# A change to a kernel

A Trainium2 kernel in raw Bass. Each change is traced through the code before it is run; then its result is given, and at the end why.

## The inputs

From the reference program:

~~~python
kernel_name = 'mk_perceiver_d2_seqx_r2_5f44da'
~~~

The reference program's inputs, by name, type and shape:

~~~text
x: float32 [1, 256, 512]
ctx_1024: float32 [1, 25088, 512]
L0_xattn_W: float32 [512, 1024]
L0_xattn_b: float32 [512]
L0_attn_Wqkv: float32 [1536, 512]
L0_attn_bqkv: float32 [1536]
L0_attn_Wo: float32 [512, 512]
L0_attn_bo: float32 [512]
L0_ffn_gate_w: float32 [16, 512]
L0_ffn_gate_bias: float32 [16]
L0_ffn_w1: float32 [16, 384, 512]
L0_ffn_w2: float32 [16, 512, 384]
L0_ffn_w3: float32 [16, 384, 512]
L0_ffn_ws1: float32 [384, 512]
L0_ffn_ws2: float32 [512, 384]
L0_ffn_ws3: float32 [384, 512]
L1_xattn_Wq: float32 [512, 512]
L1_xattn_bq: float32 [512]
L1_xattn_Wk: float32 [512, 512]
L1_xattn_bk: float32 [512]
L1_xattn_Wv: float32 [512, 512]
L1_xattn_bv: float32 [512]
L1_xattn_Wo: float32 [512, 512]
L1_xattn_bo: float32 [512]
L1_attn_w_qkv: float32 [512, 1536]
L1_attn_b_qkv: float32 [1536]
L1_attn_w_o: float32 [512, 512]
L1_attn_b_o: float32 [512]
L1_ffn_gate_w: float32 [512, 8]
L1_ffn_gate_b: float32 [8]
L1_ffn_w1: float32 [8, 512, 2048]
L1_ffn_b1: float32 [8, 2048]
L1_ffn_w2: float32 [8, 2048, 512]
L1_ffn_b2: float32 [8, 512]
L1_ffn_ln_g: float32 [512]
L1_ffn_ln_b: float32 [512]
~~~

## The kernel

This version passes the check below. Parts that the changes do not touch are left out, as marked.

~~~python
from contextlib import ExitStack
import numpy as np
import concourse.bass as bass
from concourse import mybir
P = 128
F32 = mybir.dt.float32
F32R = mybir.dt.float32r
ALU = mybir.AluOpType
ACT = mybir.ActivationFunctionType
AX = mybir.AxisListType
D = 512
NC = 4
NCTX = 25088
GT = 256
NG = NCTX // GT
NT = NCTX // P
NCH = 4 * NT
NST = (NG - 2) // 3
NPAIR = NG // 2
CW = 2 * GT
H = 16
SCALE = float(1.0 / np.sqrt(np.float32(32.0)))
NEG = -1.0e30
C_L0Q, C_L0K, C_L1XQ, C_L1XK, C_L1AQ, C_L1AK = 0, 4, 8, 12, 16, 20
R_L0X, R_L0V, R_L0O, R_XV, R_XO, R_AV, R_AO = range(7)
BSLOT = [0, 1, 2, 3, 0, 1, 2]
NPC = 32
LATE_V = {753: [(128, 0)], 755: [(128, 1)], 757: [(128, 2)], 761: [(129, 0)], 763: [(129, 1)], 765: [(129, 2)], 767: [(130, 0)], 768: [(130, 1)], 769: [(130, 2)], 771: [(131, 0)], 773: [(131, 1)], 775: [(131, 2)]}
TURN_BANK = (4, 5, 0, 1)
TURN_ACT = (0, 1, 9, 11, 13, 15)
AHEAD = 2
V_FIRST = 9
K_PLAN = [((0, 1, 2), (3, 4)), ((5, 6), ()), ((7, 8), (9, 10, 11)), ((), ())]
V_PLAN = [([], []), ([(0, (0, 1))], [(0, (2, 3))]), ([], []), ([(1, (0, 1))], [(1, (2, 3))])]
MIX = 6
RING = 8
PASSES = ((0, 0), (0, 1), (1, 0))
UP_PASSES = ((0, 0), (1, 0), (0, 1))
SEMAPHORES = """
d_x d_bc d_wkv d_bi0 d_bi1 d_bi2 d_bi3 d_c0 d_c1 d_c2 d_c3 d_v0 d_v1 d_v2 d_v3 d_v4 d_v5 d_vkept
d_l0x d_wa d_wao d_f0 d_f1 d_g0 d_raw0 d_raw1 d_raw2 d_wx d_wo d_s0 d_s1 d_q d_u0 d_u1 d_u2 d_u3 d_wl
d_p0 d_p1 d_p2 d_ln d_b2 d_b1 d_out
dve_seq pool_seq const ln_var ln_rstd ln_xn turned xt_dve xt_act
# ... lines 44 to 50 stand in the diff
    def __init__(self, sem):
        self.sem, self.n = sem, 0
    def up(self, by=1):
        self.n += by
        return by
class Waits:
    def __init__(self, e, sems):
        self.e, self.sems, self.passed = e, sems, {}
    def wait_ge(self, name, value):
        if self.passed.get(name, 0) < value:
            self.passed[name] = value
            self.e.wait_ge(self.sems[name], value)
KEPT = range(2 * NST - 15, 2 * NST - 6)
LAST_Q = NST - 1
def ring_place(r):
    return r if r < KEPT.start else r - len(KEPT)
def cs_place(q):
    return 3 if q == LAST_Q else q % 3
def pair_v(n):
    return [2 * q + j for q in range(NST) for j in range(2) if (3 * q + 2) // 2 == n]
def v_tile(n):
    return 6 * (n // 4) + n % 4
# ... lines 73 to 79 stand in the diff
    j, c = LAST_ORDER[k - LAST]
    return NT - 4 + j, c
def v_free(t):
    return 16 * (t // 4 - 2) + 12 + t % 4 + 1
def d_v(t):
    return f"d_u{t % 2 + 2 * (t // 6 % 2)}", 16 * (t // 12 + 1)
def due_k(k):
    u = (k + AHEAD) // 4 + 4
    return u if u < 2 * NG else None
def due_v(k, step):
    if k in LATE_V:
        return [(n, part, range(NC)) for n, part in LATE_V[k]] if step else []
    m = V_FIRST + 2 * ((k + AHEAD) // 4)
    return [((m + z) // 3, (m + z) % 3, cs) for z, cs in V_PLAN[(k + AHEAD) % 4][step] if (m + z) // 3 < 128]
def v_ends(k):
    return [n for step in range(2) for n, part, cs in due_v(k, step) if part == 2 and cs[-1] == NC - 1]
def turned_by(u, n):
    if n in TURN_ACT:
        return "turn_act", len(TURN_ACT) * u + TURN_ACT.index(n) + 1
    return "turn_dve", (16 - len(TURN_ACT)) * u + sum(m not in TURN_ACT for m in range(n + 1))
def lo0(x, m):
    return ("f0_plo", m + 1) if x == 0 and m < 2 else ("f0_lo", 3 * x + m - 1)
def lo1(n, h):
    return ("f1_plo", 2 * h + 2) if n == 0 else ("f1_lo", 4 * (n - 1) + 2 * h + 2)
def build(nc, a):
    ctx = ExitStack()
    with ctx:
        def sb(name, shape, dt=F32, over=None):
            return (over or ctx).enter_context(nc.sbuf_tensor(name, shape, dt))
        X = sb("X", [P, 2, D])
        XT = sb("XT", [P, NC, 256])
        BI = sb("BI", [P, 4, D])
# ... lines 112 to 119 left out
        half = sb("half", [P, 2])
        bq = sb("bq", [P, 2, NC])
        small = sb("small", [P, 1024])
        PB = ctx.enter_context(nc.psum_tensor("PB", [P, 8, 512], F32))
        vscr = nc.dram_tensor("v_scr", (2 * NST, P, D), F32, kind="Internal").ap()
        def bank(b, o=0, n=512):
            return PB[:, b, o:o + n]
# ... lines 127 to 147 left out
        OT = sb("OT", [P, NC, 256], over=late)
        WO = sb("WO", [P, NC, D], over=late)
# ... lines 150 to 177 left out
        S = {name: ctx.enter_context(nc.semaphore(name)) for name in SEMAPHORES}
# ... lines 179 to 183 left out
        sums = small[:, 0:4 * NG]
# ... lines 185 to 225 left out
        def k_done(g, part):
            return (("k_hi", "k_lo")[part], 2 * g + 2) if g < 2 else (("kr_hi", "kr_lo")[part], (1, 2)[part] * (2 * (g - 2) + 2))
# ... lines 228 to 241 left out
        def sync_program(e):
# ... lines 243 to 261 left out
            e.dma_start(X[:, :, :], a["x"]).then_inc(S["d_x"], 16)
# ... lines 263 to 301 left out
            def load_ctx(g):
                if g >= 3:
                    w.wait_ge("ctx_lo", g - 2)
# ... lines 305 to 315 left out
            def stack_k(g):
                if g >= 2:
                    w.wait_ge("s_mm", 16 * (g - 2) + 16)
# ... lines 319 to 325 left out
            def fetch_v(t):
                if t >= 8:
                    w.wait_ge("vs", v_free(t))
# ... lines 329 to 331 left out
            w.wait_ge("q_split", 1)
# ... lines 333 to 337 left out
            for k in range(NCH):
                g = k // 8
                if k % 16 == 4:
                    for t in range(k // 4 + 3, k // 4 + 7):
                        if t < NT and not v_count(t):
                            fetch_v(t)
                if k % 8 == 7 and g + 2 < NG:
                    stack_k(g + 2)
                if k % 8 == 5 and g + 7 < NG:
                    load_ctx(g + 7)
            def load_piece(n):
                if n >= 3:
                    w.wait_ge(*lo1(n - 3, 1))
                e.dma_start(RW[:, n % 3, :], a["l1f"][n]).then_inc(S[f"d_p{n % 3}"], 16)
            w.wait_ge("d_s1", 256 * NPAIR)
            e.dma_start(WO[:, :, :], a["l1x"][:, 2048:4096].rearrange("p (c n) -> p c n", c=NC)).then_inc(S["d_wo"], 16)
            w.wait_ge("vp_mm", v_count(NT - 1))
            e.dma_start(WL, a["l1a"]).then_inc(S["d_wl"], 16)
            load_piece(0)
            w.wait_ge("av_mm", 4)
            load_piece(1)
            e.dma_start(LN[:, :, :], a["lngb"].unsqueeze(0).to_broadcast([P, 2, D])).then_inc(S["d_ln"], 16)
            e.dma_start(b2, a["b2"]).then_inc(S["d_b2"], 16)
            e.dma_start(MS[:, 512:680], a["l1g"]).then_inc(S["d_b1"], 16)
            w.wait_ge("ao_mm", 4)
            load_piece(2)
            for n in range(3, NPC):
                load_piece(n)
            for i in range(2):
                w.wait_ge("y_out", i + 1)
                e.dma_start(a["out"][:, i, :], X[:, i, :]).then_inc(S["d_out"], 16)
            w.wait_ge("d_out", 32)
        def tensor_program(e):
            w = Waits(e, S)
# ... lines 372 to 381 stand in the diff
                                        xns[u][:, i, 128 * c:128 * c + 128], ident[:, :])
                        if i and c % 2:
                            m.then_inc(S["turned"], 1)
            def wait_xt(u):
                if u != 2 and u != 5:
                    w.wait_ge("xt_dve", (1, 2, 0, 3, 5)[u])
                w.wait_ge("xt_act", (1, 2, 4, 5, 7, 9)[u])
            def early_v(r, parts):
                q, j = r // 2, 128 * (r % 2)
                w.wait_ge("early_hi", q + 1)
                if r >= 3:
                    w.wait_ge("early_out", r - 2)
                for z in parts:
                    xh, wh = PASSES[z]
                    if wh:
                        w.wait_ge("wv_dve", 3)
                        w.wait_ge("wv_pool", 1)
                    if xh:
                        w.wait_ge("early_lo", q + 1)
                    for c in range(NC):
                        w.wait_ge("wkv_hi", c + 1)
                        m = e.matmul(bank(5 + r % 3), CS[:, cs_place(q), xh, c, j:j + 128], WKV[:, 2 + wh, c, :],
                                     start=(z == 0 and c == 0), stop=(z == 2 and c == 3))
                    if z == 2:
                        m.then_inc(S["early_mm"], 1)
            for n in range(NPAIR):
                for r in pair_v(n):
                    if r // 2 < LAST_Q:
                        early_v(r, range(3))
                if n == 8:
                    turn_x(0)
            wait_xt(0)
            w.wait_ge("d_l0x", 16)
            for i in range(2):
                for c in range(NC):
                    m = e.matmul(bank(2 + i), XT[:, c, 128 * i:128 * i + 128], w0[:, 0, c, :],
                                 start=(c == 0), stop=(c == NC - 1))
                m.then_inc(S["p1_mm"], 1)
            w.wait_ge("mean_rhs", 1)
            for c in range(NC):
                m = e.matmul(bank(4), SBC[:, c, :], w0[:, 1, c, :], start=(c == 0), stop=(c == NC - 1))
            m.then_inc(S["mean_mm"], 1)
            early_v(2 * LAST_Q, range(3))
# ... lines 425 to 435 stand in the diff
                    z = 2 * c + qk
                    if z >= 2:
                        w.wait_ge("qk_out", 8 * u + z - 1)
                    elif u == 0:
                        w.wait_ge("early_out", 2 * LAST_Q + 1)
                    o = 512 * qk + 128 * c
                    for k in range(NC):
                        m = e.matmul(bank(6 + qk, 0, 256), A.wq[:, k, o:o + 128], XT[:, k, :],
                                     start=(k == 0), stop=(k == NC - 1))
                    m.then_inc(S["qk_mm"], 1)
                def values(i):
                    w.wait_ge("qk_out", 8 * u + 7 + i)
                    for c in range(NC):
                        m = e.matmul(bank(6 + i), XT[:, c, 128 * i:128 * i + 128], A.wq[:, c, 1024:1536],
                                     start=(c == 0), stop=(c == NC - 1))
                    m.then_inc(S["av_mm"], 1)
                def scores(c):
                    w.wait_ge("qk_out", 8 * u + 2 * c + 2)
                    if c:
                        w.wait_ge("sc_max", 3 * (4 * u + c - 1) + 1)
                    for i in range(2):
                        z0, nz = A.rng[i][0], len(A.rng[i])
                        j0 = A.blocks[z0][1]
                        for s in range(4):
                            r = slice(32 * s, 32 * s + 32)
                            m = e.matmul(bank(s, 128 * z0, 128 * nz), A.QT[r, c, 128 * i:128 * i + 128],
                                         A.KT[r, c, 128 * j0:128 * (j0 + nz)], start=True, stop=True)
                    m.then_inc(S["sc_mm"], 1)
                def turn(c, heads=range(4)):
                    for s in heads:
                        n = 4 * c + s
# ... lines 467 to 475 left out
                def mix(c):
                    for s in range(4):
                        w.wait_ge(*turned_by(u, 4 * c + s))
                    w.wait_ge("av_out", 2 * u + 2)
                    if c >= 2:
                        w.wait_ge("amix_out", 4 * u + c - 1)
                    for z, (i, j) in enumerate(A.blocks):
                        for s in range(4):
                            h = 4 * c + s
                            m = e.matmul(
                                PB[32 * s:32 * s + 32, 6 + c % 2, 128 * i:128 * i + 128],
                                A.V[:, j, 32 * h:32 * h + 32], A.PT[c % 2][:, s, 128 * z:128 * z + 128],
                                start=(z == A.rng[i][0]), stop=(z == A.rng[i][-1]), skip_group_check=True)
                    m.then_inc(S["amix_mm"], 1)
# ... lines 490 to 498 left out
                project(0, 0)
                project(0, 1)
                project(1, 0)
                scores(0)
                for c in range(1, NC):
                    project(c, 1)
                    if c + 1 < NC:
                        project(c + 1, 0)
                    else:
                        values(0)
                    scores(c)
# ... lines 510 to 513 left out
                mix(0)
                mix(1)
# ... lines 516 to 518 left out
                mix(2)
                project_out(1, 0)
                mix(3)
# ... lines 522 to 527 left out
            turn_x(2, 6, (0, 10))
            idle_products(2, 5)
# ... lines 530 to 575 left out
            def project_k(u, kb=4, steps=range(3 * NC)):
                q, ch = u // 4, u % 4
                w.wait_ge("ctx_lo", 2 * q + 2)
                for n in steps:
                    z, c = n // NC, n % NC
                    wh, xh = PASSES[z]
                    m = e.matmul(bank(kb), WKV[:, wh, c, 128 * ch:128 * ch + 128], CTX[:, q % 2, xh, c, :],
                                 start=(n == 0), stop=(n == 3 * NC - 1))
                    if n == 3 * NC - 1:
                        m.then_inc(S["kp_mm"], 1)
            def project_v(n, part, cs=range(NC)):
                t = v_tile(n)
                q, j = t // 4, 128 * (t % 4)
                if part == 0 and cs[0] == 0:
                    w.wait_ge("ctx_lo", t // 2 + 1)
                    if n == 1:
                        w.wait_ge("k_lo", 2)
                    elif n == 2:
                        w.wait_ge("k_lo", 3)
                    elif n:
                        w.wait_ge("v_out", n if n > 3 else 1)
                xh, wh = PASSES[part]
                for c in cs:
                    m = e.matmul(bank(VBANK.get(n, 5)), CTX[:, q % 2, xh, c, j:j + 128], WKV[:, 2 + wh, c, :],
                                 start=(part == 0 and c == 0), stop=(part == 2 and c == 3))
                if part == 2 and cs[-1] == NC - 1:
                    m.then_inc(S["vp_mm"], 1)
            def scores(k, half):
                t, c = chunk(k)
                g, j = 2 * (t // 4) + c // 2, 128 * (t % 4)
                w.wait_ge(f"d_s{g % 2}", 256 * (g // 2 + 1))
                if k >= 2:
                    w.wait_ge("s_exp", 2 * (k - 2) + half + 1)
                for s in (2 * half, 2 * half + 1):
                    m = e.matmul(bank(2 * (k % 2) + half, 256 * (s % 2), 256), STK[:, g % 2, s, c % 2, j:j + 128],
                                 QS[:, s, c, :], start=True, stop=True)
                m.then_inc(S["s_mm"], 1)
            def mix(k):
# ... lines 614 to 619 stand in the diff
                        VS[:, b, 32 * s:32 * s + 32], EE[:, b, s, :],
                        start=(t == 0 and c % 2 == 0), stop=(t == NT - 1), skip_group_check=True)
                m.then_inc(S["mix_mm"], 1)
            for u in range(2):
                project_k(u, KBANK[u])
            turn_x(3)
            wait_xt(3)
            w.wait_ge("d_wx", 16)
            for c4 in range(NC):
                for c in range(NC):
                    m = e.matmul(bank(2 + c4, 0, 256), wqx[:, c, 128 * c4:128 * c4 + 128], XT[:, c, :],
                                 start=(c == 0), stop=(c == NC - 1))
                m.then_inc(S["q_mm"], 1)
            w.wait_ge("k_lo", 1)
            project_k(2, KBANK[2])
            w.wait_ge("q_out", 2)
            project_k(3, KBANK[3])
            w.wait_ge("q_split", 1)
            for m in range(V_FIRST):
                project_v(m // 3, m % 3)
            w.wait_ge("k_lo", 4)
            def project(k, step):
                u, steps = due_k(k), K_PLAN[(k + AHEAD) % 4][step]
                if u and steps:
                    if steps[0] == 0 and u > 4:
                        w.wait_ge("kr_out", u - 4)
                    project_k(u, steps=steps)
                for v in due_v(k, step):
                    project_v(*v)
            for k in range(-AHEAD, 0):
# ... lines 650 to 656 stand in the diff
                    scores(k, 1)
                project(k, 0)
                if last:
                    project(k, 1)
                if not first:
                    scores(k, 1)
                if not last:
                    project(k, 1)
# ... lines 665 to 683 stand in the diff
            def up1(n):
                pc, f = n // 4, n % 4
                w.wait_ge("f1_hi", 4 * pc + 2)
                w.wait_ge("f1_xs", 1)
                w.wait_ge("f1_xs_act", 1)
                if n >= 4:
                    w.wait_ge("f1_gelu", n - 3)
                for z, (wh, xh) in enumerate(UP_PASSES):
                    if wh:
                        w.wait_ge(*lo1(pc, 0))
                    if xh:
                        w.wait_ge("f1_xs", 3)
                    w1 = WS1[pc % 2][:, 0, wh, :].rearrange("p (c n) -> p c n", c=NC)
                    for c in range(NC):
                        m = e.matmul(bank(n % 4, 0, 256), w1[:, c, 128 * f:128 * f + 128], XS1[:, xh, c, :],
                                     start=(z == 0 and c == 0), stop=(z == 2 and c == 3))
                m.then_inc(S["f1_up"], 1)
            def down1(n, i):
                pc, f = n // 4, n % 4
                x, fc = n // 16, n % 16
                w.wait_ge("f1_hlo", n + 1)
                w.wait_ge(*lo1(pc, 1))
                if fc == 0 and x == 1:
                    w.wait_ge("b2_out", 2)
                if fc == 0 and x >= 2:
                    w.wait_ge("f1_acc", 2 * (x - 2) + i + 1)
                for z, (hh, wh) in enumerate(PASSES):
                    w2 = WS1[pc % 2][:, 1, wh, :].rearrange("p (f n) -> p f n", f=4)
                    m = e.matmul(bank(4 + 2 * (x % 2) + i), HS1[:, n % 4, hh, 128 * i:128 * i + 128], w2[:, f, :],
                                 start=(fc == 0 and z == 0), stop=(fc == 15 and z == 2))
                if i:
                    m.then_inc(S["f1_dn"], 1)
# ... lines 716 to 743 left out
        def scalar_program(e):
            w = Waits(e, S)
            def move_xt(u):
                w.wait_ge("turned", 2 * u + 2)
                e.activation(XT[:, 2:4, :], bank(1).rearrange("p (c i) -> p c i", c=2), ACT.Copy).then_inc(S["xt_act"], 1)
            w.wait_ge("d_wkv", 16)
            for c in range(NC):
                z = slice(512 * c, 512 * c + 512)
                e.activation(WKV[:, 2, c, :], wraw[:, z], ACT.Copy).then_inc(S["wkv_hi"], 1)
            for n in range(NPAIR):
                for r in pair_v(n)[0:2:2]:
# ... lines 755 to 760 left out
                    e.activation(CS[:, cs_place(q), 0].rearrange("p c j -> p (c j)"), src, ACT.Copy).then_inc(S["early_hi"], 1)
                if n in (12, 15, 18, 21):
# ... lines 763 to 766 left out
                    e.activation(WKV[:, 0, c, :], wraw[:, z], ACT.Copy).then_inc(S["wkv_hi"], 1)
# ... lines 768 to 773 left out
            def split0(x, m):
# ... lines 775 to 780 left out
                e.activation(WS[:, r, m, 0, :], WF[:, r, m, :], ACT.Copy).then_inc(S["f0_hi"], 1)
            def attention(A):
# ... lines 783 to 800 left out
                def turned_out(n):
# ... lines 802 to 804 left out
                    e.activation(A.PT[n // 4 % 2][:, n % 4, :], bank(TURN_BANK[n % 4], 0, A.W), ACT.Copy).then_inc(S["turn_act"], 1)
# ... lines 806 to 829 left out
            def take_xt(u, XS_, name):
                w.wait_ge("turned", 2 * u + 2)
                e.activation(XS_[:, 0, 2:4, :], bank(7).rearrange("p (c i) -> p c i", c=2), ACT.Copy).then_inc(S[name + "_act"], 1)
                for b in (1, 0):
                    if b == 0:
                        w.wait_ge(name, 2)
                    e.activation(XT[:, 2 * b:2 * b + 2, :], bank(6 + b).rearrange("p (c i) -> p c i", c=2),
                                 ACT.Copy).then_inc(S["xt_act"], 1)
# ... lines 838 to 843 left out
            attention(attn[0])
            w.wait_ge("amix_mm", 4)
            split0(0, 2)
            take_xt(2, XS, "f0_xs")
            for x in range(17):
                for k in range(3):
                    silu(3 * x + k)
                    if x == 0 and k == 2:
                        w.wait_ge("gate_mm", 1)
                        e.activation(sc0, bank(3, 0, 32), ACT.Sigmoid).then_inc(S["gate_sig"], 1)
                    if x + 1 < 17:
                        split0(x + 1, k)
            def k_hi(u):
                w.wait_ge("kp_mm", u + 1)
                e.activation(KHL[:, u // 2, 0, u % 2, :], bank(KBANK[u]), ACT.Identity,
                             bias=BC[:, C_L1XK + u:C_L1XK + u + 1]).then_inc(S["k_hi"], 1)
            def exps(k, half):
                b = k % RING
                w.wait_ge("s_max", 2 * k + half + 1)
                if k >= RING:
                    w.wait_ge("mix_mm", k - RING + 1)
                for s in (2 * half, 2 * half + 1):
                    m = e.activation(EE[:, b, s, :], bank(2 * (k % 2) + half, 256 * (s % 2), 256), ACT.Exp,
                                     bias=nm[:, b, s:s + 1], accum_out=su[:, b, s:s + 1])
                m.then_inc(S["s_exp"], 1)
            for u in range(2):
                k_hi(u)
            move_xt(3)
            for u in range(2, 4):
                k_hi(u)
                w.wait_ge("q_split", 1)
                stack_q(e, 3, ((0, 1), (2, 3))[u - 2])
# ... lines 876 to 883 stand in the diff
                if n >= 2:
                    w.wait_ge("f1_dn" if h else "f1_up", 4 * (n - 2) + 4)
                for p in range(2):
                    z = slice(1024 * p, 1024 * p + 1024)
                    e.activation(WS1[n % 2][:, h, 0, z], src[:, z], ACT.Copy).then_inc(S["f1_hi"], 1)
            def gelu(n):
                w.wait_ge("f1_up", n + 1)
                if n >= 4:
                    w.wait_ge("f1_hlo", n - 3)
                e.activation(HF1[:, n % 4, :], bank(n % 4, 0, 256), ACT.Gelu,
                             bias=b1[:, n:n + 1]).then_inc(S["f1_gelu"], 1)
            split1(0, 0)
            split1(0, 1)
            w.wait_ge("turned", 2 * 4 + 2)
            d, s, o = XT[:, 2:4, :], bank(1).rearrange("p (c i) -> p c i", c=2), attn[1].roll
            e.activation(d[:, :, 0:256 - o], s[:, :, o:256], ACT.Copy).then_inc(S["xt_act"], 1)
            e.activation(d[:, :, 256 - o:256], s[:, :, 0:o], ACT.Copy).then_inc(S["xt_act"], 1)
            attention(attn[1])
            take_xt(5, XS1, "f1_xs")
            w.wait_ge("d_b1", 16)
            for n in range(128):
                gelu(n)
                if n == 2:
                    w.wait_ge("g1_sub", 1)
                    e.activation(t81, t81, ACT.Exp).then_inc(S["g1_exp"], 1)
                if n // 4 + 1 < NPC and n % 4 in (1, 2):
                    split1(n // 4 + 1, n % 4 - 1)
        def vector_program(e):
            w = Waits(e, S)
            seq = Tally(S["dve_seq"])
            def moments(src, i):
                e.bn_stats(st[:, i, :], src[:, i, :]).then_inc(seq.sem, seq.up())
# ... lines 916 to 918 left out
                e.tensor_scalar(rstd[:, i:i + 1], mv[:, i, 1:2], 1e-5, None, ALU.add).then_inc(S["ln_var"], 1)
            def normalised(u, i):
                w.wait_ge("ln_rstd", 2 * u + i + 1)
                e.tensor_scalar(xns[u][:, i, :], X[:, i, :], mv[:, i, 0:1], rstd[:, i:i + 1],
# ... lines 923 to 932 left out
            def early_out(r):
# ... lines 934 to 937 left out
                e.tensor_tensor(v_place(r), bank(5 + r % 3), BI[:, BSLOT[R_XV], :], ALU.add).then_inc(S["early_out"], 1)
            for n in range(NPAIR):
                w.wait_ge(f"d_c{n % 4}", 16 * (n // 4 + 1))
                e.tensor_reduce(
                    sums[:, 8 * n:8 * n + 8], AR[:, 2048 * (n % 4):2048 * (n % 4) + 2048].rearrange("p (g f) -> p g f", f=GT),
                    axis=AX.X, op=ALU.add).then_inc(S["sums"], 1)
# ... lines 944 to 946 left out
                if n == 4:
                    w.wait_ge("d_x", 16)
                    for i in range(2):
                        moments(X, i)
# ... lines 951 to 956 left out
            e.tensor_reduce(csum, sums.rearrange("p (g c) -> p c g", c=NC), axis=AX.X, op=ALU.add).then_inc(seq.sem, seq.up())
# ... lines 958 to 961 left out
            for i in range(2):
                e.tensor_tensor(X[:, i, :], X[:, i, :], BI[:, 0, :], ALU.add).then_inc(S["x_bias"], 1)
            for i in range(2):
                w.wait_ge("p1_mm", i + 1)
                w.wait_ge("x_bias", i + 1)
                e.tensor_tensor(X[:, i, :], X[:, i, :], bank(2 + i), ALU.add).then_inc(seq.sem, seq.up())
            e.wait_ge(seq.sem, seq.n)
            w.wait_ge("mean_mm", 1)
            for i in range(2):
                e.tensor_tensor(X[:, i, :], X[:, i, :], bank(4), ALU.add).then_inc(S["x_mean"], 1)
                w.wait_ge("x_mean", i + 1)
                moments(X, i)
# ... lines 974 to 976 left out
            def attention(A):
# ... lines 978 to 987 left out
                def values_out(i):
                    w.wait_ge("av_mm", 2 * u + i + 1)
                    e.tensor_tensor(A.V[:, i, :], bank(6 + i), BI[:, BSLOT[A.rv], :], ALU.add).then_inc(S["av_out"], 1)
                def maxima(c):
                    n = 4 * u + c
                    w.wait_ge("sc_mm", n + 1)
                    e.tensor_tensor(A.SM[:, c], PB[:, 0:4, 0:A.W], A.mask[:, 0:A.W].unsqueeze(1).to_broadcast([P, 4, A.W]),
                                    ALU.add).then_inc(S["sc_max"], 1)
                    w.wait_ge("sc_max", 3 * n + 1)
                    for i in range(2):
                        z0, nz = A.rng[i][0], len(A.rng[i])
                        e.tensor_reduce(nm_a[:, c, :, i], A.SM[:, c, :, 128 * z0:128 * (z0 + nz)],
                                        axis=AX.X, op=ALU.max, negate=True).then_inc(S["sc_max"], 1)
# ... lines 1001 to 1022 left out
                for i in range(2):
                    e.tensor_tensor(X[:, i, :], X[:, i, :], BI[:, BSLOT[A.ro], :], ALU.add).then_inc(S["x_abias"], 1)
# ... lines 1025 to 1039 left out
                for i in range(2):
                    w.wait_ge("ao_mm", 2 * u + i + 1)
                    e.tensor_tensor(X[:, i, :], X[:, i, :], bank(2 + i), ALU.add).then_inc(S["x_attn"], 1)
                    w.wait_ge("x_attn", 2 * u + i + 1)
                    moments(X, i)
                    normalised(2 + 3 * u, i)
            attention(attn[0])
            def ranks(dst, v, E, n):
# ... lines 1048 to 1058 left out
                e.tensor_tensor(g, g, t, ALU.add).then_inc(seq.sem, seq.up())
                e.wait_ge(seq.sem, seq.n)
                e.tensor_reduce(dst.rearrange("p (g a) -> p g a", g=n), g, axis=AX.X, op=ALU.add).then_inc(seq.sem, seq.up())
# ... lines 1062 to 1086 left out
            def add0(x, i):
# ... lines 1088 to 1090 left out
                e.scalar_tensor_tensor(
                    out=X[:, i, :], in0=bank(4 + 2 * (x % 2) + i), scalar=comb0[:, i, x:x + 1] if x < 16 else 1.0,
                    in1=X[:, i, :], op0=ALU.mult, op1=ALU.add).then_inc(S["f0_acc"], 1)
# ... lines 1094 to 1098 left out
            def groups_ranked():
                w.wait_ge("gate_sig", 1)
                w.wait_ge("d_g0", 16)
                e.tensor_tensor(v3, s3, gb0.unsqueeze(1).to_broadcast([P, 2, 16]), ALU.add).then_inc(seq.sem, seq.up())
# ... lines 1103 to 1108 left out
                e.tensor_reduce(gs, t4, axis=AX.X, op=ALU.add).then_inc(seq.sem, seq.up())
            def groups_kept():
# ... lines 1111 to 1115 left out
                e.tensor_scalar(t4, gmb, -1.0, 1.0e30, ALU.add, ALU.mult).then_inc(seq.sem, seq.up())
                e.wait_ge(seq.sem, seq.n)
                e.tensor_tensor(v, v, t16, ALU.add).then_inc(seq.sem, seq.up())
            def experts_ranked(i):
                ranks(rk[:, 16 * i:16 * i + 16], v[:, 16 * i:16 * i + 16], 16, 1)
            def combined():
# ... lines 1122 to 1126 left out
                e.tensor_reduce(t1, t3, axis=AX.X, op=ALU.add).then_inc(seq.sem, seq.up())
                e.wait_ge(seq.sem, seq.n)
                e.tensor_scalar(t1, t1, 1e-20, None, ALU.add).then_inc(seq.sem, seq.up())
# ... lines 1130 to 1134 left out
            def split_hi(g, parts=range(2)):
                w.wait_ge(f"d_raw{g % 3}", 16 * (g // 3 + 1))
                if g >= 4:
                    w.wait_ge("kp_mm", 4 * (g // 2 - 2) + 4)
                    if v_count(2 * (g - 4) + 1):
                        w.wait_ge("vp_mm", v_count(2 * (g - 4) + 1))
                z = slice(GT * (g % 2), GT * (g % 2) + GT)
                for p in parts:
                    e.tensor_copy(CTX[:, g // 2 % 2, 0, 2 * p:2 * p + 2, z],
                                  RAW[:, g % 3, 512 * p:512 * p + 512].rearrange("p (c j) -> p c j", c=2)).then_inc(S["ctx_hi"], 1)
            def split_lo(g):
                w.wait_ge("ctx_hi", 2 * g + 2)
                z = slice(GT * (g % 2), GT * (g % 2) + GT)
                e.tensor_tensor(CTX[:, g // 2 % 2, 1, :, z], RAW[:, g % 3, :].rearrange("p (c j) -> p c j", c=NC),
                                CTX[:, g // 2 % 2, 0, :, z].bitcast(F32), ALU.subtract).then_inc(S["ctx_lo"], 1)
# ... lines 1150 to 1173 left out
                        for i in range(2):
                            add0(1, i)
                    if x >= 3 and k:
                        add0(x - 1, k - 1)
                    if x + 1 < 17:
                        split0(x + 1, k)
                    elif k < 2:
                        (split_hi, split_lo)[k](0)
            def k_lo(u):
                w.wait_ge("k_hi", u + 1)
                e.scalar_tensor_tensor(
                    out=KHL[:, u // 2, 1, u % 2, :], in0=bank(KBANK[u]), scalar=BC[:, C_L1XK + u:C_L1XK + u + 1],
                    in1=KHL[:, u // 2, 0, u % 2, :].bitcast(F32), op0=ALU.add, op1=ALU.subtract).then_inc(S["k_lo"], 1)
            def k_raw(u):
                n, ch = u - 4, u % 4
                w.wait_ge("kp_mm", u + 1)
                if n >= 2:
                    w.wait_ge("kr_lo", 2 * (n - 1))
                e.tensor_scalar(KR[:, n % 2, :], bank(4), BC[:, C_L1XK + ch:C_L1XK + ch + 1], None,
                                ALU.add).then_inc(S["kr_out"], 1)
            def v_out(n):
                t = v_tile(n)
                w.wait_ge("vp_mm", n + 1)
                if t >= 8:
                    w.wait_ge("vs", v_free(t))
                e.tensor_tensor(V[:, t % 8, :], bank(VBANK.get(n, 5)), BI[:, BSLOT[R_XV], :], ALU.add).then_inc(S["v_out"], 1)
            def maxima(k, half):
                w.wait_ge("s_mm", 2 * k + half + 1)
                e.tensor_reduce(
                    nm[:, k % RING, 2 * half:2 * half + 2], bank(2 * (k % 2) + half).rearrange("p (s i) -> p s i", s=2),
                    axis=AX.X, op=ALU.max, negate=True).then_inc(S["s_max"], 1)
# ... lines 1205 to 1210 stand in the diff
                add0(16, i)
                if i:
                    normalised(3, 0)
                w.wait_ge("f0_acc", 33 + i)
                moments(X, i)
            normalised(3, 1)
            for u in range(2):
                k_lo(u)
            move_xt(3)
            split_hi(2)
            for c4 in range(NC):
                w.wait_ge("q_mm", c4 + 1)
                e.tensor_scalar(qf[:, 256 * c4:256 * c4 + 256], bank(2 + c4, 0, 256),
                                BC[:, C_L1XQ + c4:C_L1XQ + c4 + 1], SCALE, ALU.add, ALU.mult).then_inc(S["q_out"], 1)
            hl = [QHL[:, h].rearrange("p c j -> p (c j)") for h in range(2)]
            w.wait_ge("q_out", NC)
            e.tensor_copy(hl[0], qf).then_inc(seq.sem, seq.up())
            e.wait_ge(seq.sem, seq.n)
            e.tensor_tensor(hl[1], qf, hl[0].bitcast(F32), ALU.subtract).then_inc(S["q_split"], 1)
            for u in range(2, 4):
                k_lo(u)
            split_hi(3)
            for n in range(3):
                v_out(n)
            split_hi(4, (0,))
            for k in range(NCH):
                if (k + AHEAD) % 4 == 3 and due_k(k):
                    k_raw(due_k(k))
                for n in v_ends(k - 1):
                    v_out(n)
                maxima(k, 0)
# ... lines 1242 to 1259 stand in the diff
                normalised(4, i)
            attention(attn[1])
            split_xt(5, XS1, "f1_xs")
            def split1(n, h):
                src = RW[:, n % 3, 2048 * h:2048 * h + 2048]
                for p in range(2):
                    z = slice(1024 * p, 1024 * p + 1024)
                    w.wait_ge("f1_hi", 4 * n + 2 * h + p + 1)
                    e.tensor_tensor(WS1[n % 2][:, h, 1, z], src[:, z], WS1[n % 2][:, h, 0, z].bitcast(F32),
                                    ALU.subtract).then_inc(S["f1_lo"], 1)
            def hidden1(n):
                w.wait_ge("f1_gelu", n + 1)
                if n >= 4:
                    w.wait_ge("f1_dn", n - 3)
                e.tensor_copy(HS1[:, n % 4, 0, :], HF1[:, n % 4, :]).then_inc(S["f1_hhi"], 1)
            def add1(x, i):
                if x == 7 and i == 0:
                    w.wait_ge("f1_half", 1)
                else:
                    w.wait_ge("f1_dn", 16 * x + 16)
                w.wait_ge("f1_acc" if x else "b2_out", 2 * (x - 1) + i + 1 if x else 2)
                e.scalar_tensor_tensor(
                    out=ACC[:, i, :], in0=bank(4 + 2 * (x % 2) + i), scalar=comb1[:, i, x:x + 1], in1=ACC[:, i, :],
                    op0=ALU.mult, op1=ALU.add).then_inc(S["f1_acc"], 1)
            mxv, sv = small[:, 160:162], small[:, 162:164]
            l3, t3, b3 = (z.rearrange("p (i n) -> p i n", i=2) for z in (lg1, t81, bank(7, 0, 16)))
            def logits_less_max():
                w.wait_ge("g1_mm", 1)
                w.wait_ge("d_b1", 16)
                e.tensor_tensor(l3, b3, gbb.unsqueeze(1).to_broadcast([P, 2, 8]), ALU.add).then_inc(seq.sem, seq.up())
                e.wait_ge(seq.sem, seq.n)
                e.tensor_scalar(lg1, lg1, 1.0 / 0.9, None, ALU.mult).then_inc(seq.sem, seq.up())
                e.wait_ge(seq.sem, seq.n)
                e.tensor_reduce(mxv, l3, axis=AX.X, op=ALU.max).then_inc(seq.sem, seq.up())
                e.wait_ge(seq.sem, seq.n)
                e.tensor_tensor(t3, l3, mxv.unsqueeze(2).to_broadcast([P, 2, 8]), ALU.subtract).then_inc(S["g1_sub"], 1)
            def kept_and_combined():
# ... lines 1297 to 1302 left out
                e.tensor_reduce(sv, t3, axis=AX.X, op=ALU.add).then_inc(seq.sem, seq.up())
# ... lines 1304 to 1307 left out
            for n in range(128):
# ... lines 1309 to 1322 left out
                if n == 11:
                    w.wait_ge("d_ln", 16)
                    for i in range(2):
                        e.tensor_tensor(X[:, i, :], X[:, i, :], lnb, ALU.add).then_inc(S["x_lnb"], 1)
# ... lines 1327 to 1331 left out
            def y(i):
# ... lines 1333 to 1337 left out
                e.scalar_tensor_tensor(out=X[:, i, :], in0=ACC[:, i, :], scalar=rstd[:, i:i + 1], in1=X[:, i, :],
                                       op0=ALU.mult, op1=ALU.add).then_inc(S["y_out"], 1)
# ... lines 1340 to 1345 left out
        def gpsimd_program(e):
# ... lines 1347 to 1351 left out
            chained(e.memset(half[:, :], -0.5))
# ... lines 1353 to 1371 left out
            def rstd_of(u, i):
                w.wait_ge("ln_var", 2 * u + i + 1)
                e.tensor_tensor(rstd[:, i:i + 1], rstd[:, i:i + 1], half[:, i:i + 1], ALU.pow).then_inc(S["ln_rstd"], 1)
# ... lines 1375 to 1428 left out
            def split_lo(g, parts):
                for c in parts:
                    w.wait_ge("ctx_hi", 2 * g + c // 2 + 1)
# ... lines 1432 to 1434 left out
                    if c == NC - 1:
                        m.then_inc(S["ctx_lo"], 1)
            def scale_v(k):
                b = k % RING
                t, c = chunk(k)
                w.wait_ge("s_rcp", k + 1)
                if v_count(t):
                    w.wait_ge("v_out", v_count(t))
                else:
                    w.wait_ge(*d_v(t))
                e.tensor_tensor(
                    VS[:, b, :].rearrange("p (s d) -> p s d", s=4),
                    V[:, t % 8, 128 * c:128 * c + 128].rearrange("p (s d) -> p s d", s=4),
                    rc[:, b, :].unsqueeze(2).to_broadcast([P, 4, 32]), ALU.mult).then_inc(S["vs"], 1)
            def k_high(u):
                n, g, ch = u - 4, u // 2, u % 2
                w.wait_ge("kr_out", n + 1)
                if ch == 0:
                    w.wait_ge(f"d_s{g % 2}", 256 * (g // 2))
                e.tensor_copy(KHL[:, g % 2, 0, ch, :], KR[:, n % 2, :]).then_inc(S["kr_hi"], 1)
            def k_low(u, half):
                n, g, ch = u - 4, u // 2, u % 2
                z = slice(GT * half, GT * half + GT)
                w.wait_ge("kr_hi", n + 1)
                e.tensor_tensor(KHL[:, g % 2, 1, ch, z], KR[:, n % 2, z], KHL[:, g % 2, 0, ch, z].bitcast(F32),
                                ALU.subtract).then_inc(S["kr_lo"], 1)
            split_lo(2, range(NC))
            split_lo(3, range(NC))
            for k in range(NCH):
# ... lines 1464 to 1472 left out
                if (k + AHEAD) % 8 in (2, 3, 4, 5) and (k + AHEAD) // 8 + 4 < NG:
                    split_lo((k + AHEAD) // 8 + 4, ((2, 3, 4, 5).index((k + AHEAD) % 8),))
            scale_v(NCH - 1)
# ... lines 1476 to 1511 left out
def layout(inp):
# ... lines 1513 to 1521 left out
    ctx = f["ctx_1024"].reshape(NG, GT, NC, P).transpose(0, 3, 2, 1).reshape(NG, P, NC * GT)
# ... lines 1523 to 1565 left out
~~~

## The check

Each version is built for the chip and then run in the instruction-level simulator with its race detector on. The run must end, and the outputs must be finite and agree with the reference within bounds. A version can fail by a data race, a semaphore race, a deadlock, NaN or inf, wrong values, a read of memory that it has not written, or a refusal by the build. The simulator fills memory that was never written with NaN and refuses most reads of bytes that still belong to an earlier tile. The race detector takes semaphore waits and drains, with what follows from them, as order. Queue order serves between TensorE's matmuls and transposes, except in the row-tile case below; on another engine it does not order a compute instruction's write after an earlier compute instruction's read, whatever the distance. It also counts as data races, when nothing orders them, two engines on one PSUM bank and 32-partition quadrant, reads included; two matmuls from different row tiles of one tiling mode into one bank and quadrant; and two Pool instructions in which different Q7 cores both read or both write the same 16 partitions, the cores being counted from each operand's start partition. A wait on an engine's compute instruction covers its earlier compute instructions. Most reads of SBUF or PSUM bytes last written under another tensor's name are refused, padding included.

## Change 1, to the kernel above

~~~diff
--- before.py
+++ after.py
@@ -44,7 +44,7 @@
 wkv_hi wv_dve wv_pool wk_pool sums early_hi early_lo early_mm early_out p1_mm x_bias mean_rhs mean_mm x_mean
 bq_scaled qk_mm qk_out av_mm av_out x_abias sc_mm sc_max sc_exp sc_rcp scaled turn_mm turn_dve turn_act amix_mm amix_out ao_mm x_attn
 f0_xs f0_xs_act f0_hi f0_lo f0_plo f0_up f0_silu f0_mul f0_hhi f0_hlo f0_dn f0_acc gate_mm gate_sig gate_comb
-ctx_hi ctx_lo kp_mm k_hi k_lo kr_out kr_hi kr_lo q_mm q_out q_split vp_mm v_out s_mm s_max s_exp s_rcp vs mix_mm ot_dve ot_act xo_mm x_xo x_xbias
+ctx_hi ctx_lo kp_mm k_hi k_lo kr_out kr_hi kr_lo q_mm q_out q_split vp_mm v_out s_mm s_max s_exp s_rcp vs mix_mm ot xo_mm x_xo x_xbias
 f1_xs f1_xs_act f1_hi f1_lo f1_plo f1_up f1_gelu f1_hhi f1_hlo f1_dn f1_acc g1_mm g1_sub g1_exp g1_comb g1_turn g1_pt b2_mm b2_out f1_half x_lnb y_out
 """.split()
 class Tally:
@@ -73,7 +73,10 @@
 def v_count(t):
     return 4 * (t // 6) + t % 6 + 1 if t % 6 < 4 else 0
 LAST = NCH - 16
-LAST_ORDER = [(j, c) for half in range(2) for j in range(3) for c in (2 * half, 2 * half + 1)] + [(3, c) for c in range(NC)]
+LAST_ORDER = [(j, c) for c in range(3) for j in range(3)] + [(3, c) for c in range(3)] + [(j, 3) for j in range(4)]
+TAIL = NCH - 10
+HEADS_OUT = ((0, 2), (2, 3), (3, 4))
+HEADS_DONE = [LAST + LAST_ORDER.index((3, c1 - 1)) + 1 for c0, c1 in HEADS_OUT]
 def chunk(k):
     if k < LAST:
         return 4 * (k // 16) + k % 4, k % 16 // 4
@@ -372,10 +375,10 @@
             def idle_products(n, b):
                 for _ in range(n):
                     e.matmul(bank(b, 0, 128), ident[:, :], ident[:, :], start=True, stop=True)
-            def turn_x(u, b=0, idle=(0, 0)):
+            def turn_x(u, b=0, idle=(0, 0), ib=5):
                 w.wait_ge("const", 1)
                 for i in range(2):
-                    idle_products(idle[i], 5)
+                    idle_products(idle[i], ib)
                     w.wait_ge("ln_xn", 2 * u + i + 1)
                     for c in range(NC):
                         m = e.transpose(bank(b + c // 2, 256 * (c % 2) + 128 * i, 128),
@@ -425,11 +428,11 @@
             early_v(2 * LAST_Q + 1, range(2))
             def attention(A):
                 u = A.u
-                turn_x(1 + 3 * u, 0, (9 * u, 0))
+                turn_x(1 + 3 * u, 0, (9 * u, 0), 3)
                 if u == 0:
                     early_v(2 * LAST_Q + 1, (2,))
                 else:
-                    idle_products(2, 5)
+                    idle_products(2, 3)
                 wait_xt(1 + 3 * u)
                 w.wait_ge(A.d_w, 16)
                 def project(c, qk):
@@ -614,6 +617,8 @@
                 t, c = chunk(k)
                 b = k % RING
                 w.wait_ge("vs", k + 1)
+                if k >= HEADS_DONE[1]:
+                    w.wait_ge("ot", 2)
                 for s in range(4):
                     m = e.matmul(
                         PB[32 * s:32 * s + 32, 6 + c // 2, 256 * (c % 2):256 * (c % 2) + 256],
@@ -650,7 +655,15 @@
                 for step in range(2):
                     project(k, step)
             w.wait_ge("d_q", 256)
-            for k in range(NCH):
+            def project_heads(c, i):
+                w.wait_ge("ot", max(c, 1))
+                w.wait_ge("d_wo", 16)
+                w.wait_ge("kr_out", 2 * NG - 4)
+                w.wait_ge("v_out", v_count(NT - 1))
+                m = e.matmul(bank(4 + i), OT[:, c, 128 * i:128 * i + 128], WO[:, c, :], start=(c == 0), stop=(c == NC - 1))
+                if c == NC - 1:
+                    m.then_inc(S["xo_mm"], 1)
+            for k in range(TAIL):
                 first, last = k % MIX == 0, k % MIX == MIX - 1
                 scores(k, 0)
                 if first:
@@ -665,19 +678,23 @@
                 if k % MIX == MIX - 1:
                     for n in range(max(k - MIX - 1, 0), k - 1):
                         mix(n)
-            for n in range(NCH - NCH % MIX - 2, NCH):
+            for k in range(TAIL, NCH):
+                scores(k, 0)
+                project(k, 0)
+                if k == NCH - 1:
+                    project_heads(1, 0)
+                scores(k, 1)
+                project(k, 1)
+                mix(k - 2)
+                if k in (NCH - 3, NCH - 2):
+                    project_heads(0, k - NCH + 3)
+            project_heads(1, 1)
+            for i in range(2):
+                project_heads(2, i)
+            for n in (NCH - 2, NCH - 1):
                 mix(n)
-            w.wait_ge("ot_dve", 1)
-            w.wait_ge("d_wo", 16)
-            for i in range(2):
-                for c in range(2):
-                    e.matmul(bank(2 + i), OT[:, c, 128 * i:128 * i + 128], WO[:, c, :], start=(c == 0), stop=False)
-            w.wait_ge("ot_act", 1)
-            for i in range(2):
-                for c in range(2, NC):
-                    m = e.matmul(bank(2 + i), OT[:, c, 128 * i:128 * i + 128], WO[:, c, :],
-                                 start=False, stop=(c == NC - 1))
-                m.then_inc(S["xo_mm"], 1)
+            for i in range(2):
+                project_heads(3, i)
             attention(attn[1])
             turn_x(5, 6, (0, 10))
             idle_products(2, 5)
@@ -876,8 +893,6 @@
             for k in range(NCH):
                 exps(k, 0)
                 exps(k, 1)
-            w.wait_ge("mix_mm", NCH)
-            e.activation(OT[:, 2:4, :].rearrange("p c i -> p (c i)"), bank(7), ACT.Copy).then_inc(S["ot_act"], 1)
             def split1(n, h):
                 src = RW[:, n % 3, 2048 * h:2048 * h + 2048]
                 w.wait_ge(f"d_p{n % 3}", 16 * (n // 3 + 1))
@@ -1205,6 +1220,11 @@
             def reciprocals(k):
                 w.wait_ge("s_exp", 2 * k + 2)
                 e.reciprocal(rc[:, k % RING, :], su[:, k % RING, :]).then_inc(S["s_rcp"], 1)
+            def heads_out(n):
+                c0, c1 = HEADS_OUT[n]
+                w.wait_ge("mix_mm", HEADS_DONE[n])
+                e.tensor_copy(OT[:, c0:c1, :].rearrange("p c i -> p (c i)"),
+                              bank(6 + c0 // 2, 256 * (c0 % 2), 256 * (c1 - c0))).then_inc(S["ot"], 1)
             split_hi(1)
             split_lo(1)
             for i in range(2):
@@ -1242,18 +1262,19 @@
                 maxima(k, 1)
                 if k >= 1:
                     reciprocals(k - 1)
+                if k in (NCH - 4, NCH - 3):
+                    heads_out(k - NCH + 4)
                 if k in (8, 9):
                     w.wait_ge("d_bi0", 32)
                     e.tensor_tensor(X[:, k - 8, :], X[:, k - 8, :], BI[:, BSLOT[R_XO], :], ALU.add).then_inc(S["x_xbias"], 1)
                 if (k + AHEAD) % 8 in (0, 4) and (k + AHEAD) // 8 + 4 < NG:
                     split_hi((k + AHEAD) // 8 + 4, ((0, 4).index((k + AHEAD) % 8),))
             reciprocals(NCH - 1)
-            w.wait_ge("mix_mm", NCH - 2)
-            e.tensor_copy(OT[:, 0:2, :].rearrange("p c i -> p (c i)"), bank(6)).then_inc(S["ot_dve"], 1)
+            heads_out(2)
             w.wait_ge("x_xbias", 2)
             for i in range(2):
                 w.wait_ge("xo_mm", i + 1)
-                e.tensor_tensor(X[:, i, :], X[:, i, :], bank(2 + i), ALU.add).then_inc(S["x_xo"], 1)
+                e.tensor_tensor(X[:, i, :], X[:, i, :], bank(4 + i), ALU.add).then_inc(S["x_xo"], 1)
                 w.wait_ge("x_xo", i + 1)
                 moments(X, i)
             for i in range(2):
~~~

### Trace

1. Hunks in order.
- Semaphore list: `ot_dve ot_act` become `ot`.
- `LAST_ORDER` is reordered; `TAIL`, `HEADS_OUT` and `HEADS_DONE` are added.
- `turn_x` gains `ib=5`; `attention` passes bank 3 for its idle products.
- Tensor `mix` gains a wait on `ot` 2 for k >= `HEADS_DONE[1]`.
- `project_heads` writes banks 4 and 5 from OT and WO.
- The main loop stops at TAIL, and a tail loop mixes one chunk per trip. The old projection into banks 2 and 3 goes.
- Scalar loses its `mix_mm` NCH wait and its OT copy.
- Vector gains `heads_out`, and the X add reads `bank(4 + i)`.

2. Constants. NG=98, NT=196, NCH=784, LAST=768, TAIL=774=129*6. The new order has 9+3+4=16 entries, each (j,c) once: 768-770 c=0, 771-773 c=1, 774-776 c=2, 777-779 tile j=3 with c=0,1,2, and 780-783 c=3. `HEADS_DONE` is (3,1) at index 10, giving 779; (3,2) at 11, giving 780; (3,3) at 15, giving 784.

3. Is every chunk mixed once? At k=773 the main loop mixes 766..771. Tail k=774 mixes 772, k=783 mixes 781, and the last loop mixes 782 and 783. No gap and no repeat.

4. Does V arrive for the earlier tiles? Tile 193 is first used at 769, and v 129 ends at k=765. Tile 194 is used at 770: its part 2 is in `project(769, 1)`, and Vector runs `v_out(130)` at k=770. `scale_v(770)` needs `s_rcp` 771, produced in Vector's trip 771, and `v_out` 131. Tile 195 is used at 777; `project(775, 1)` still occurs in the tail, and `v_out(131)` comes at Vector k=776. The bank 5 order for n=131 is `v_out` 131, set before. The V slot for 195 needs `vs` 752, which concerns chunks before LAST. Supply holds.

5. Do the stacked keys hold? `g` is 96 for c 0,1 and 97 for c 2,3. First use of 97 is k=774, waiting `d_s1` 256*49. `stack_k(97)` waits `s_mm` 1536, meaning chunks 0..767. Chunks 777 and 778 return to g=96, slot 0, which no later stack overwrites because g=98 does not exist.

6. Can the waits close a ring? Vector k=780 runs both maxima and `reciprocals(779)`, then `heads_out(0)` on `mix_mm` 779. Tensor issues `mix(778)` at k=780 after both score halves; it needs `vs` 779, from `reciprocals(778)` in Vector trip 779. Vector k=781: `heads_out(1)` needs 780, `mix(779)` at Tensor k=781, whose `vs` 780 rests on `reciprocals(779)`, already issued. Tensor k=782: `mix(780)` waits `ot` 2, after scores(782) are issued, so Vector is not starved. `project_heads(0,0)` at Tensor 781 waits `ot` 1, given at Vector 780. Scores(783,1) follow `project_heads(1,0)`, also `ot` 1. After the loop, c=2 needs `ot` 2. `heads_out(2)` waits 784, after `mix(783)`, which waits only `vs` 784; `reciprocals(783)` stands before it. c=3 then waits `ot` 3. No cycle appears.

7. Exps with the smaller mix lag: `exps(783)` needs `mix_mm` 776, the mix of 775, issued at Tensor k=777. VS and rc slots are freed by the same chain through `s_exp`.

8. Does a PSUM read collide with mixing? `heads_out(0)` reads all of bank 6 after chunk 778; chunks 779..783 have c of 2 or 3, bank 7. `heads_out(1)` reads bank 7 columns 0..255 after chunk 779; chunk 780 is the next writer of bank 7 and waits `w.wait_ge("ot", 2)`. `heads_out(2)` reads after all mixes. The start flag is only at t==0 with even c, so c=3 keeps its written bits, and hardware allows a synchronised read in the middle of accumulation (the Trainium skill, PSUM).

9. Banks 4 and 5. The last `k_raw` is u=195, so `kr_out` totals 192, equal to `2 * NG - 4`. `v_count(195)`=132 equals the last `v_out`. Both waits stand before the first write, and neither bank has another writer in the tail. Each bank accumulates c=0,1,2,3 with start at 0 and stop at 3. `xo_mm` rises 1, 2 in i order. Scores stay in banks 0..3, so nothing clears bits in 4 or 5. Vector's add now reads the matching banks.

10. Idle products. They could have met Vector's read of bank 5, but now go to bank 3. Its last readers are maxima and exps of chunk 783 half 1; Tensor has passed `vs` 784, which follows `s_rcp`, hence `s_exp`, hence `s_max`. The later row-tiled `scores(0)` into bank 3 waits `qk_out`, which follows `qk_mm` of matmuls issued after the idle ones. For u=0 the first count is 9*0=0 and the else branch is not taken. `turn_x(5...)` keeps bank 5 by default.

11. Operands. OT[:, 2:3] flattened is 256 elements, matching `bank(7, 0, 256)`; OT[:, 0:2] is 512 against bank 6. Vector writes SBUF from one PSUM input, which is legal. WO is waited by `d_wo` 16; its load hangs on `d_s1` alone, finished long before, so no dependence on the tail.

12. OT is written earlier now, at 779 mixes instead of 782. OT lies over `late`, whose older tenants are in lines left out. Its neighbour WO is loaded after `d_s1`, before the last chunks finish, which hints at an early-dead region but does not prove it.

13. Removed block: Scalar's wait on `mix_mm` 784 also stood before `split1(0, 0)`. That split now waits only `d_p0` for n=0 and writes WS1[0]. Scalar has passed `s_max` 1568, so all score reads of STK and QS are done, and `vp_mm` 132 through the DMA covers CTX and WKV. EE and VS, read by mixes 782 and 783, are not covered. If what Scalar writes in WS1[0] lies over EE or VS, a data race follows. Their placement is left out and cannot be settled. Later Scalar work waits `turned` 10, which is behind everything.

14. Leftover uses of `ot_dve` or `ot_act`: both incs and both waits shown are gone; none is printed elsewhere.

15. Weighing: printed lines show order and progress throughout. The riskiest new access is `heads_out(1)` reading bank 7 while c=3 is pending, closed by `mix`'s wait on `ot` 2. The open risk is the lost `mix_mm` wait before WS1[0], a possible data race. The forecast is a pass.

Verdict before the run: it passes the check (chance of passing: 71 in 100).

### Result

The version passed the check. It also gave the right result on a Trainium2 chip.

## Why change 1 passed

A near version failed with a data race:

~~~text
PsumBankConflict: PSUM bank conflict (core 0): DVE READ(PB) and the earlier PE WRITE(PB) both use PSUM bank 6, partitions 0-31, and nothing orders them: the earlier instruction is PE instruction #12727 and engine DVE is only synchronized with PE instructions through #12726.
Prior Instruction I-18505 :  PE Matmult wait:S[vs]>=779 out=[dt.float32@PB_set+3328:[[4096, 32], [1, 256]]] in=[dt.float32@EE_set+2048:[[8192, 128], [1, 256]], dt.float32@VS_set+256:[[1024, 128], [1, 32]]] start_tensor_calc=False stop_tensor_calc=True tile_size=(128, 32) tile_position=(0, 0) 
[cut]
~~~

From that version to this one:

~~~diff
--- before.py
+++ after.py
@@ -76,5 +76,6 @@
 LAST_ORDER = [(j, c) for c in range(3) for j in range(3)] + [(3, c) for c in range(3)] + [(j, 3) for j in range(4)]
 TAIL = NCH - 10
-HEADS_DONE = [LAST + LAST_ORDER.index((3, c)) + 1 for c in range(NC)]
+HEADS_OUT = ((0, 2), (2, 3), (3, 4))
+HEADS_DONE = [LAST + LAST_ORDER.index((3, c1 - 1)) + 1 for c0, c1 in HEADS_OUT]
 def chunk(k):
     if k < LAST:
@@ -617,4 +618,6 @@
                 b = k % RING
                 w.wait_ge("vs", k + 1)
+                if k >= HEADS_DONE[1]:
+                    w.wait_ge("ot", 2)
                 for s in range(4):
                     m = e.matmul(
@@ -654,5 +657,5 @@
             w.wait_ge("d_q", 256)
             def project_heads(c, i):
-                w.wait_ge("ot", c + 1)
+                w.wait_ge("ot", max(c, 1))
                 w.wait_ge("d_wo", 16)
                 w.wait_ge("kr_out", 2 * NG - 4)
@@ -1218,7 +1221,9 @@
                 w.wait_ge("s_exp", 2 * k + 2)
                 e.reciprocal(rc[:, k % RING, :], su[:, k % RING, :]).then_inc(S["s_rcp"], 1)
-            def heads_out(c):
-                w.wait_ge("mix_mm", HEADS_DONE[c])
-                e.tensor_copy(OT[:, c, :], bank(6 + c // 2, 256 * (c % 2), 256)).then_inc(S["ot"], 1)
+            def heads_out(n):
+                c0, c1 = HEADS_OUT[n]
+                w.wait_ge("mix_mm", HEADS_DONE[n])
+                e.tensor_copy(OT[:, c0:c1, :].rearrange("p c i -> p (c i)"),
+                              bank(6 + c0 // 2, 256 * (c0 % 2), 256 * (c1 - c0))).then_inc(S["ot"], 1)
             split_hi(1)
             split_lo(1)
@@ -1258,5 +1263,5 @@
                 if k >= 1:
                     reciprocals(k - 1)
-                if k >= NCH - 4 and k < NCH - 1:
+                if k in (NCH - 4, NCH - 3):
                     heads_out(k - NCH + 4)
                 if k in (8, 9):
@@ -1266,5 +1271,5 @@
                     split_hi((k + AHEAD) // 8 + 4, ((0, 4).index((k + AHEAD) % 8),))
             reciprocals(NCH - 1)
-            heads_out(3)
+            heads_out(2)
             w.wait_ge("x_xbias", 2)
             for i in range(2):
~~~

Copying heads out while mixing continues is safe only if no TensorE write to the copied bank and quadrant can overlap the read. The message applies that rule, and the PSUM page states it by bank and quadrant, whatever the columns.

The near version waited for `LAST + LAST_ORDER.index((3, c)) + 1`, which is 778 for c=0, then read bank 6. Chunk 778 is (3, 1): it writes bank 6 at columns 256 to 511. The message names that write: `S[vs]>=779` belongs to `mix(778)`, and 3328 = 6*512 + 256. Vector was synchronized only through #12726, likely the last matmul of `scores(780, 1)`, which `maxima(780, 1)` had waited for.

Here `HEADS_OUT` starts with (0, 2), so `heads_out(0)` waits for 779 and copies both halves of bank 6 in one read. Chunks 779 to 783 have c of 2 or 3 and write only bank 7.

Bank 7 has the same hazard: `heads_out(1)` reads c=2 after 780 mixes, while chunks 780 to 783 still write c=3. `if k >= HEADS_DONE[1]` with `w.wait_ge("ot", 2)` holds `mix(780)` until that copy is done. The near version lacked this wait; the message does not reach that pair, and its failure there is not run.

The trace in hindsight. The forecast was right. Step 8 decided it, with the counts 779, 780 and 784 of step 2: it closes the bank 6 and bank 7 reads by the right lines.

Step 9 is false in "neither bank has another writer in the tail": `project(775, 1)` runs in the tail loop and writes bank 5 for n=131. The `v_out` wait for 132 still orders it before `project_heads`.

Step 13 is false in "read by mixes 782 and 783": `mix(781)` is issued after `scores(783, 1)`, so mixes 781, 782 and 783 are uncovered.

Steps 12 and 13 rested on left-out placements. The passing check settles that its detector found no race over OT or `WS1[0]`; the placements remain unprinted.

To carry over. When a PSUM copy is moved ahead of the end of an accumulation, check every matmul still to come against the whole bank and quadrant, other columns included, and find the wait on each side of the read.
